# A change to a kernel

A Trainium2 kernel in raw Bass. Each change is traced through the code before it is run; then its result is given, and at the end why.

## The inputs

From the reference program:

~~~python
kernel_name = 'mk_metaformer_d2_conv_nchw96_r2_6967a9'
~~~

The reference program's inputs, by name, type and shape:

~~~text
x: float32 [4, 48, 64, 64]
L0_conv_in_w: float32 [96, 48]
L0_conv_in_b: float32 [96]
L0_conv_dw_w: float32 [96, 1, 3, 3]
L0_conv_dw_b: float32 [96]
L0_conv_x_proj_weight: float32 [4, 5, 96]
L0_conv_dt_projs_weight: float32 [4, 96, 3]
L0_conv_dt_projs_bias: float32 [4, 96]
L0_conv_A_logs: float32 [384, 1]
L0_conv_Ds: float32 [384]
L0_conv_ln_w: float32 [96]
L0_conv_ln_b: float32 [96]
L0_conv_out_w: float32 [48, 96]
L0_conv_out_b: float32 [48]
L0_ffn_W1: float32 [192, 48]
L0_ffn_b1: float32 [192]
L0_ffn_W2: float32 [48, 192]
L0_ffn_b2: float32 [48]
L1_conv_in_proj_w: float32 [192, 48]
L1_conv_conv2d_w: float32 [96, 1, 3, 3]
L1_conv_m_in_proj_w: float32 [192, 96]
L1_conv_m_conv1d_w: float32 [96, 1, 3]
L1_conv_m_conv1d_b: float32 [96]
L1_conv_m_x_proj_w: float32 [38, 96]
L1_conv_m_dt_proj_w: float32 [96, 6]
L1_conv_m_dt_proj_b: float32 [96]
L1_conv_m_A_log: float32 [96, 16]
L1_conv_m_D: float32 [96]
L1_conv_m_out_proj_w: float32 [96, 96]
L1_conv_out_proj_w: float32 [48, 96]
L1_ffn_W1: float32 [192, 48]
L1_ffn_b1: float32 [192]
L1_ffn_W2: float32 [48, 192]
L1_ffn_b2: float32 [48]
~~~

## The kernel

This version passes the check below. Parts that the changes do not touch are left out, as marked.

~~~python
from contextlib import ExitStack
import concourse.bass as bass
from concourse import mybir
F32 = mybir.dt.float32
BF16 = mybir.dt.bfloat16
F16 = mybir.dt.float16
F8 = mybir.dt.float8e5
ALU = mybir.AluOpType
ACT = mybir.ActivationFunctionType
B, C, H, W = 4, 48, 64, 64
T = H * W
DI = 96
K4 = 4
R0 = 3
NS = 16
R1 = 6
P = 128
J = DI // 32
ROWS = 8
CH = ROWS * W
NCH = T // CH
TC = 1024
# ... lines 23 to 29 stand in the diff
NCS = T // CS
LEAD = 4
def done(i):
# ... lines 33 to 42 stand in the diff
def clear_past(pool, past):
    for sem in past:
        pool.sem_clear(sem)
def bcast(ap, n):
    return ap.unsqueeze(1).broadcast_to([ap.shape[0], n, ap.shape[1]])
class Mem:
    def __init__(self, nc, scope, sems):
        self.nc, self.scope, self.sems = nc, scope, sems
    def sb(self, name, shape, dtype=F32):
        return self.scope.enter_context(self.nc.sbuf_tensor(name, shape, dtype))
    def ps(self, name, shape, dtype=F32):
        return self.scope.enter_context(self.nc.psum_tensor(name, shape, dtype))
    def sem(self, name):
        handle = self.nc.alloc_semaphore(name=name)
# ... lines 57 to 61 left out
class Weights:
    def __init__(self, nc, m, D, G, ps, ps_dt, ps_low):
        self.nc, self.D, self.G, self.ps_dt, self.ps_low = nc, D, G, ps_dt, ps_low
# ... lines 65 to 76 left out
        self.dtw = m.sb("dtw", [B * R0 + 1, J * K4 * P])
        self.dt_parts = [m.sb(f"dt_part{i}", [B * R0 + 1, J * K4 * P], BF16) for i in range(3)]
# ... lines 79 to 84 left out
        self.first = [(G["pack_norm"][:], D["pack_norm"])]
# ... lines 86 to 104 left out
    def act_alog(self, act):
        act.wait_ge(self.loaded, 16 * (len(self.loads) + J))
        for n in range(4):
            rows = slice(32 * n, 32 * n + 32)
            self.nc.scalar.activation(self.G["a1"][rows], self.R["l1_alog"][rows, :, n::4], ACT.Exp).then_inc(self.alog_exp, 1)
        self.nc.scalar.activation(self.G["ln1"][:], self.G["eps"][:, 2:3], ACT.Ln).then_inc(self.alog_exp, 1)
    def sp_first(self, sp):
        for dst, src in self.first:
# ... lines 113 to 124 left out
    def sp_scan(self, sp):
        sp.wait_ge(self.stored, 16 * 6)
        wdt, dtw0, loaded = self.G["scan_w"], self.D["dtw0"], self.G["scan_w_loaded"]
        for g, part in enumerate(W_PARTS):
            sp.dma_start(wdt[DTR * g:DTR * g + DTR].rearrange("r j k p -> r (j k p)"), dtw0[part, 0:DTR, :]).then_inc(loaded, 16)
# ... lines 130 to 142 left out
    def pool_shape(self, pool):
        nc, G, R, n = self.nc, self.G, self.R, 0
# ... lines 145 to 155 left out
        for j in range(J):
            rows = slice(32 * j, 32 * j + 32)
# ... lines 158 to 161 left out
            for first, at in ((2, 0), (0, NS)):
                nc.gpsimd.tensor_copy(G["wdt"][rows, DI + at:DI + at + NS].rearrange("p (g i) -> p g i", g=2),
                                      xbc[:, first:first + 2, :]).then_inc(self.shaped, 1)
            nc.gpsimd.tensor_copy(G["seld"][rows, :], R["ident"][rows, rows]).then_inc(self.shaped, 1)
        pool.wait_ge(self.shaped, 18)
        rows = slice(DI, P)
# ... lines 168 to 170 left out
    def pe_bias(self, pe):
        pe.wait_ge(self.loaded, 16 * (len(self.loads) + J))
        for j in range(J):
            last = self.nc.tensor.matmul(self.ps, self.out0[:, j, 0, :], self.lnb[:, j:j + 1],
                                         start=(j == 0), stop=(j == J - 1))
        last.then_inc(self.bias_mm, 1)
# ... lines 177 to 187 left out
    def dve_make(self, dve):
        nc, G, made, cast = self.nc, self.G, self.made, self.cast
# ... lines 190 to 197 left out
        nc.vector.tensor_tensor(G["out0_bias"][:], self.ps, self.outb[:], ALU.add).then_inc(made, 1)
# ... lines 199 to 210 left out
class Norm:
    def __init__(self, nc, m, G, tag, eps, q, sq, rs):
        self.nc, self.G, self.eps, self.q, self.sq, self.rs = nc, G, eps, q, sq, rs
        self.centred, self.squared, self.var, self.log, self.rstd = (
            m.sem(f"{tag}_{x}") for x in ("centred", "squared", "var", "log", "rstd"))
    def pe_centre(self, src, s):
        for p in range(2):
            last = self.nc.tensor.matmul(self.q[s][:, p, :], self.G["cmat"][:], src[:, p, :], start=True, stop=True)
        last.then_inc(self.centred, 1)
# ... lines 220 to 222 left out
    def pe_var(self, pe, i, s):
        pe.wait_ge(self.squared, i + 1)
        for p in range(2):
            last = self.nc.tensor.matmul(self.q[s][:, 2 + p, :], self.G["omat"][:], self.sq[s][:, p, :],
                                         start=True, stop=True)
        last.then_inc(self.var, 1)
    def act_rstd(self, act, i, s):
        act.wait_ge(self.var, i + 1)
        self.nc.scalar.activation(self.rs[s][:], self.q[s][:, 2:4, :], ACT.Ln,
                                  bias=self.G["eps"][:, self.eps:self.eps + 1]).then_inc(self.log, 1)
        act.wait_ge(self.log, i + 1)
        self.nc.scalar.activation(self.rs[s][:], self.rs[s][:], ACT.Exp, scale=-0.5).then_inc(self.rstd, 1)
# ... lines 235 to 240 left out
FFN_CHAIN = {"centre": 1.1, "square": 0.8, "var": 1.1, "rstd": 1.4, "quantise": 0.8, "hid0": 0.7, "hid16_0": 1.1,
             "hid1": 0.7, "hid16_1": 1.1, "hid8": 2.3, "out": 1.1, "out16": 0.8, "add": 1.3}
class Ffn:
    def __init__(self, nc, m, G, layer, q, sq, rs):
        self.nc, self.G, self.layer, self.q = nc, G, layer, q
# ... lines 246 to 251 left out
        self.x_ready, self.biased, self.hid8, self.out_mm, self.out16, self.outb, self.done = (
            m.sem(f"f{layer}_{x}") for x in ("x_ready", "biased", "hid8", "out_mm", "out16", "outb", "done"))
    def dve_quantise(self, dve, i, s):
        self.norm.dve_scale(dve, i, s, self.x8[s][:]).then_inc(self.x_ready, 1)
    def pe_hidden(self, pe, i, s, p):
# ... lines 257 to 262 left out
        for u in range(4):
            last = self.nc.tensor.matmul(self.q[s][0:DI, u, :], w1[:, u, :], self.x8[s][:, p, :],
                                         start=True, stop=True)
        last.then_inc(self.hid[p], 1)
    def act_hidden(self, act, i, s, p):
        act.wait_ge(self.hid[p], i + 1)
        self.nc.scalar.activation(self.h16[s][:, 4 * p:4 * p + 4, :], self.q[s][0:DI, :, :],
                                  ACT.Identity).then_inc(self.hid16[p], 1)
# ... lines 271 to 278 left out
    def dve_hidden(self, dve, i, s):
# ... lines 280 to 282 left out
        for half in range(2):
            self.nc.vector.tensor_scalar(h[:, :, half, :], h[:, :, half, :], b1[:, half:half + 1], 0.0,
                                         ALU.add, ALU.max).then_inc(self.biased, 1)
# ... lines 286 to 288 left out
    def pe_out(self, pe, i, s):
# ... lines 290 to 292 left out
        for p in range(2):
            for hf in range(2):
                for bl in range(2):
                    rows, u = slice(64 * bl, 64 * bl + 64), 2 * bl + hf
                    last = self.nc.tensor.matmul(self.q[s][rows, p, :], w2[:, u, rows], self.h8[s][:, 4 * p + u, :],
                                                 start=(hf == 0), stop=(hf == 1))
        last.then_inc(self.out_mm, 1)
    def act_out(self, act, i, s):
        act.wait_ge(self.out_mm, i + 1)
        self.nc.scalar.activation(self.o16[s][:], self.q[s][:, 0:2, :], ACT.Identity).then_inc(self.out16, 1)
    def dve_out(self, dve, i, s, x):
        b2 = self.G[f"b2_{self.layer}"]
        dve.wait_ge(self.out16, i + 1)
        self.nc.vector.tensor_scalar(self.o16[s][:], self.o16[s][:], b2[:, 0:1], None, ALU.add).then_inc(self.outb, 1)
        dve.wait_ge(self.outb, i + 1)
        self.nc.vector.tensor_tensor(x, x, self.o16[s][:], ALU.add).then_inc(self.done, 1)
# ... lines 309 to 322 left out
    sp.dma_start(tile, src[:, :, tokens(i, size)].rearrange("b d t -> d b t")).then_inc(sem, 16)
def store_dense(sp, dst, tile, i, sem, size=CH):
    sp.dma_start(dst[:, :, tokens(i, size)].rearrange("b d t -> d b t"), tile[:]).then_inc(sem, 16)
def load_pack(sp, tile, src, i, sem, size=CH):
    sp.dma_start(tile[:], src[:, :, tokens(i, size)].rearrange("j p t -> p j t")).then_inc(sem, 16)
def store_pack(sp, dst, tile, i, sem, size=CH):
    sp.dma_start(dst[:, :, tokens(i, size)].rearrange("j p t -> p j t"), tile[:]).then_inc(sem, 16)
def load_unpacked(sp, tile, src, i, sem, size=CH):
    for j in range(J):
        sp.dma_start(tile[32 * j:32 * j + 32, :, :],
                     src[j, :, tokens(i, size)].rearrange("(b d) t -> d b t", b=B)).then_inc(sem, 16)
def store_unpacked(sp, dst, tile, i, sem, size=CH):
    for j in range(J):
# ... lines 336 to 350 stand in the diff
    for name, length in chain.items():
# ... lines 352 to 382 stand in the diff
        self.low, self.acc = ([m.sb(f"{tag}_{n}{r}", [DI, CH]) for r in range(2)] for n in ("low", "acc"))
        self.inner_mm, self.low_out, self.pair_mm, self.tap, self.tapped = (
            m.sem(f"{tag}_{n}") for n in ("inner_mm", "low_out", "pair_mm", "tap", "tapped"))
    def lead_pe(self, pe):
        lead(pe, self.inner_mm, self.pair_mm)
    def lead_dve(self, dve):
        lead(dve, self.tap, self.tapped)
    def inner_of(self, pe, s, b, u):
        rows, at = (slice(0, C + 1), 2 * W) if b % 2 == 0 else (slice(64, CIN), W)
        pe.wait_ge(self.low_out, freed(u))
        self.nc.tensor.matmul(self.q1[b % 2][:], self.inner[rows, :], self.cv[s][rows, b, at:at + CH],
                              start=True, stop=True).then_inc(self.inner_mm, 1)
    def products(self, pe, s, b, u):
# ... lines 396 to 399 left out
        pe.wait_ge(self.tapped, freed(u))
        out = self.q[r][:].rearrange("d (r w) -> d r w", w=W)
        src = self.cv[s][0:CIN, b, 0:CH].rearrange("c (r w) -> c r w", w=W)
        for tap in (1, 0, 2):
            o, i = COLUMNS[tap]
            last = self.nc.tensor.matmul(out[:, :, o], self.pairs[:, tap, :], src[:, :, i], start=(tap == 1), stop=(tap == 2))
        last.then_inc(self.pair_mm, 1)
    def copy_low(self, act, b, u):
        act.wait_ge(self.inner_mm, done(u))
        act.wait_ge(self.tapped, freed(u))
        self.nc.scalar.activation(self.low[b % 2][:], self.q1[b % 2][:], ACT.Identity).then_inc(self.low_out, 1)
    def add_taps(self, dve, b, u):
# ... lines 412 to 415 left out
        for k, tap in enumerate((1, 0, 2)):
# ... lines 417 to 420 left out
            self.nc.vector.scalar_tensor_tensor(acc[:, :, o], low[:, :, i], self.taps[:, tap:tap + 1], before[:, :, o],
                                                ALU.mult, ALU.add).then_inc(self.tap if k < 2 else self.tapped, 1)
COLUMNS = ((slice(1, W), slice(0, W - 1)), (slice(0, W), slice(0, W)), (slice(0, W - 1), slice(1, W)))
# ... lines 424 to 430 left out
def front0_phase(nc, D, G, sems, past):
    with ExitStack() as scope:
# ... lines 433 to 439 left out
        def bank(s, half):
            return qn[s][0:DI, 2 * half:2 * half + 2, :].rearrange("d a t -> d (a t)")
# ... lines 442 to 468 left out
        def _(sp):
# ... lines 470 to 497 left out
            def store_bc(i):
# ... lines 499 to 501 left out
                for name, rows in (("dt0", slice(0, B * K4 * R0)), ("bc0", slice(64, DI))):
# ... lines 503 to 511 left out
            for i in range(NCH):
# ... lines 513 to 515 left out
                if i + 2 < NCH:
                    load_rows(i + 2)
                store_z(i)
                if i == NCH - 3:
                    weights.sp_store(sp)
                if i == NCH - 2:
                    weights.sp_scan(sp)
            store_bc(NCH - 1)
            for s in range(2):
                sp.wait_ge(stored[s], (NCH // 2) * nst)
        @block.tensor
        def _(pe):
            conv.lead_pe(pe)
            lead(pe, proj, norm.centred)
            pe.wait_ge(weights.consts, 16 * len(weights.first))
# ... lines 531 to 545 left out
            def project(u):
                i, b = u // B, u % B
                s = i % 2
                if b == 0:
                    pe.wait_ge(left, freed(i))
                pe.wait_ge(act_z, done(u))
                last = nc.tensor.matmul(q[s], G["l0_xproj"][:, b, :], z[s][:, b, :], start=(b == 0), stop=(b == B - 1))
                if b == B - 1:
                    last.then_inc(proj, 1)
# ... lines 555 to 559 left out
            for u in range(UNITS + 2):
# ... lines 561 to 564 left out
                if norm_at(u) is not None:
                    centre(norm_at(u))
                if norm_at(u - 1) is not None:
# ... lines 568 to 572 left out
        def _(act):
            act.preload_act_table_set(LOG_EXP_SET)
            lead(act, conv.low_out, act_z, hi, mid)
            weights.act_load(act)
            act.wait_ge(weights.consts, 16 * len(weights.first))
            def silu(u):
# ... lines 579 to 583 left out
                nc.scalar.activation(z[s][:, b, :], conv.acc[b % 2][:], ACT.Silu, bias=G["l0_dwb"][:, 0:1]).then_inc(act_z, 1)
            def split_hi(i):
# ... lines 586 to 588 left out
                nc.scalar.activation(bc[i % 2][:, 0, :], q[i % 2], ACT.Identity).then_inc(hi, 1)
            def split_mid(i):
                act.wait_ge(left, done(i))
                nc.scalar.activation(bc[i % 2][:, 1, :], rest[i % 2][:], ACT.Identity).then_inc(mid, 1)
# ... lines 593 to 598 left out
            act.preload_act_table_set(SILU_SET)
            act.wait_ge(weights.early_loaded, 16 * len(weights.early))
            for u in range(UNITS + 4):
# ... lines 602 to 609 left out
                if norm_at(u) is not None:
                    norm.act_square(act, norm_at(u), 0)
                if norm_at(u - 1) is not None:
                    act.preload_act_table_set(LOG_EXP_SET)
# ... lines 614 to 616 left out
                    act.preload_act_table_set(SILU_SET)
        @block.vector
        def _(dve):
            conv.lead_dve(dve)
            lead(dve, left, lo)
            def scale(n):
# ... lines 623 to 625 left out
            def taps(u):
                dve.wait_ge(act_z, freed(u))
# ... lines 628 to 636 left out
            for n in range(AHEAD):
                scale(n)
            weights.dve_conv(dve)
            for u in range(UNITS + 4):
                if norm_at(u - 2) is not None:
                    scale(norm_at(u - 2))
                if u < UNITS:
                    taps(u)
                if u >= 3 and (u - 3) % B == B - 1:
                    split_left((u - 3) // B)
                if u >= 4 and (u - 4) % B == B - 1:
                    split_lo((u - 4) // B)
                if u == PREPARE + 1:
                    weights.dve_make(dve)
def scan0_phase(nc, D, G, sems, past):
    with ExitStack() as scope:
        m = Mem(nc, scope, sems)
        z = [m.sb(f"b_z{r}", [P, T]) for r in range(2)]
        yrow, ycol = (m.sb(f"b_{n}", [P, T]) for n in ("yrow", "ycol"))
        dtx = [m.sb(f"b_dt{k}", [BIAS_ROW + 3, T], BF16) for k in range(K4)]
        bcx = m.sb("b_bc", [DI, T], BF16)
# ... lines 658 to 676 stand in the diff
        block = scope.enter_context(nc.Block())
        def seen(tile, col, piece, parts=1, part=0):
            size = T // NTC // parts
            start = piece * (T // NTC) + part * size
            if not col:
                return tile[:, start:start + size]
            return tile.rearrange("p (h w) -> p w h", h=H)[:, start // H:(start + size) // H, :]
        def seen_rows(tile, col, piece, v):
            if not col:
                return seen(tile, col, piece, TC // CH, v)
            start = (piece * TC + v * CH) // H
            return tile.rearrange("p (h w) -> p h w", h=H)[:, :, start:start + CH // H]
        def by_rows(ap, col):
            return ap.rearrange("p (w h) -> p h w", h=H) if col else ap
        def by_column(ap, col):
            return ap.rearrange("p (w h) -> p w h", h=H) if col else ap
        def half(i, v):
            return 2 * i + v + 1 + LEAD
        def in_order(back):
            return ((0, 1), (1, 0)) if back else ((0, 0), (1, 1))
        def adds_done(j, st):
            return (n - NTC) * j + max(0, st + 1 - NTC) + LEAD
        @block.sync
        def _(sp):
            def load_dt(k):
                for g, part in enumerate(X_PARTS):
                    sp.dma_start(dtx[k][DTR * g:DTR * g + DTR, :], D["dt0"][part, DTR * k:DTR * k + DTR, :]).then_inc(dt_loaded[k], 16)
                sp.dma_start(dtx[k][BIAS_ROW:BIAS_ROW + 3, :], D["ones"].broadcast_to([3, T])).then_inc(dt_loaded[k], 16)
            def load_z(j):
                sp.dma_start(z[j % 2][:], D["z0"][j]).then_inc(z_loaded[j % 2], 16)
            def store(j):
                for c in range(NTC):
                    piece = steps[3 * NTC + c][3]
                    sp.wait_ge(added, adds_done(j, 3 * NTC + c))
                    sp.nop(nofuse=True)
                    part = slice(piece * TC, piece * TC + TC)
                    sp.dma_start(D["y0"][j, :, part], yrow[:, part]).then_inc(y_stored, 16)
            sp.sem_inc(y_stored, 16 * NTC)
            load_dt(order[0][0])
            load_z(0)
            sp.dma_start(bcx[:], D["bc0"].rearrange("a r t -> (a r) t")).then_inc(bc_loaded, 16)
            for k, _, _ in order[1:]:
                load_dt(k)
            load_z(1)
            for j in range(J):
                if j + 2 < J:
                    sp.wait_ge(u_ready, j * n + n + LEAD)
                    load_z(j + 2)
                store(j)
            sp.wait_ge(y_stored, 16 * NTC * (J + 1))
            sp.nop(nofuse=True)
# ... lines 728 to 742 stand in the diff
                k, col, back, piece, first = steps[st]
                v = in_order(back)[o][1]
# ... lines 745 to 808 stand in the diff
                dve.wait_ge(b_mm, half(i, o))
                nc.vector.tensor_tensor(u[s][:, part], u[s][:, part], q_b[:], ALU.mult).then_inc(driven, 1)
            def scan(i, s, back, first):
                way = slice(None, None, -1) if back else slice(None)
                dve.wait_ge(driven, half(i, 1))
                dve.wait_ge(da_ready, done(i))
                dve.wait_ge(scanned, done(i - 1))
                dve.wait_ge(read, half(i - 2, 1))
                carried = 0.0 if first else h[1 - s][:, 0:1] if back else h[1 - s][:, TC - 1:TC]
                nc.vector.tensor_tensor_scan(h[s][:, way], q_a[s][:, way], u[s][:, way], carried,
                                             ALU.mult, ALU.add).then_inc(scanned, 1)
            def times_c(j, st, o):
                i, s, piece = j * n + st, st % 2, steps[st][3]
                v = in_order(steps[st][2])[o][1]
                part = slice(v * CH, v * CH + CH)
                dve.wait_ge(scanned, done(i))
                dve.wait_ge(c_mm, half(i, o))
                if st < NTC:
                    dve.wait_ge(merged, NTC * j + LEAD)
                    at = piece * TC + v * CH
                    nc.vector.tensor_tensor(ycol[:, at:at + CH], h[s][:, part], q_c[:], ALU.mult).then_inc(read, 1)
# ... lines 830 to 844 stand in the diff
            dve.wait_ge(a_loaded, 32)
# ... lines 846 to 855 stand in the diff
            clear_past(pool, past)
            def merge(j, m, c):
                rows = slice(c * TC // W, (c + 1) * TC // W)
                part = yrow[:, c * TC:c * TC + TC].rearrange("p (h w) -> p h w", w=W)
                if m == 0:
                    pool.wait_ge(y_begun, NTC * j + NTC)
                    pool.wait_ge(added, adds_done(j, 2 * NTC - 1))
                nc.gpsimd.tensor_tensor(part, part, ycol[:].rearrange("p (w h) -> p h w", w=W)[:, rows, :],
                                        ALU.add).then_inc(merged, 1)
            for i in range(J * n + 2):
                j, st = divmod(i, n)
                if j < J:
                    s = st % 2
# ... lines 869 to 877 stand in the diff
                    s = st % 2
                    k, col, back, piece, first = steps[st]
                    pool.wait_ge(read, half(i - 2, 1))
                    if not col:
                        m, odd = divmod(st - 2 * NTC, 2)
                        if odd == 0:
                            merge(j, m, steps[3 * NTC + m][3])
                        pool.wait_ge(merged, NTC * j + m + 1 + LEAD)
                    y = (yrow, ycol)[col][:, piece * TC:piece * TC + TC]
                    pool.wait_ge(added, adds_done(j, st - 1))
                    nc.gpsimd.tensor_tensor(y, y, g[s][:], ALU.add).then_inc(added, 1)
def load_cv_unit(eng, D, G, v, loaded):
    i, b = v // B, v % B
# ... lines 891 to 893 left out
    eng.dma_start(cva[0:C + 1, :], xpad[b, :, row:row + ROWS + 2, :].rearrange("c r w -> c (r w)")).then_inc(loaded, 16)
    eng.dma_start(cva[64:64 + C + 1, 0:CH],
                  xpad[b, :, row + 1:row + 1 + ROWS, :].rearrange("c r w -> c (r w)")).then_inc(loaded, 16)
    eng.dma_start(cvb[0:C + 1, :],
                  xpad[b, :, row + 2:row + 2 + ROWS, :].rearrange("c r w -> c (r w)")).then_inc(loaded, 16)
    eng.dma_start(cvb[64:64 + C + 1, :].rearrange("c (r w) -> c r w", w=W)[:, :, 0:W - 1],
                  xpad[b, :, row + 2:row + 2 + ROWS, 1:W]).then_inc(loaded, 16)
def back0_phase(nc, D, G, sems, past):
    with ExitStack() as scope:
# ... lines 903 to 918 left out
        def _(pool):
            for s in range(SLOTS):
                nc.gpsimd.memset(xin[s][:], 0.0).then_inc(zeroed, 1)
            lead(pool, sum_half, y_summed, sq_half, sq_summed)
# ... lines 923 to 926 left out
            def add_three(src, s, i, half, whole):
                nc.gpsimd.tensor_tensor(ys[s][:], src[s][:, 0, :], src[s][:, 1, :], ALU.add).then_inc(half, 1)
                pool.wait_ge(half, done(i))
                nc.gpsimd.tensor_tensor(ys[s][:], ys[s][:], src[s][:, 2, :], ALU.add).then_inc(whole, 1)
            def y_sum(pool, i, s):
                pool.wait_ge(loaded[s], dma_done(i, s, 48, SLOTS))
                pool.wait_ge(var, freed(i, SLOTS))
# ... lines 934 to 944 left out
        def _(sp):
# ... lines 946 to 948 left out
            def load(sp, i, s):
                sp.wait_ge(x1, freed(i, SLOTS))
# ... lines 951 to 970 left out
        def _(pe):
            lead(pe, mean, var, proj, norm.centred, ffn.norm.centred)
            def y_mean(pe, i, s):
                pe.wait_ge(y_summed, done(i))
                pe.wait_ge(xn_ready, freed(i, SLOTS))
# ... lines 976 to 979 left out
            def project(pe, i, s):
                pe.wait_ge(normed, done(i))
                for j in range(J):
                    for p in range(2):
                        rows = slice(64 * p, 64 * p + 64)
                        last = nc.tensor.matmul(q[s][:, 1 + 2 * p, :], G["out0"][rows, j, p, :], y[s][rows, j, :],
                                                start=(j == 0), stop=(j == J - 1))
                last.then_inc(proj, 1)
# ... lines 988 to 997 left out
        def _(act):
            act.preload_act_table_set(LOG_EXP_SET)
            lead(act, squared, log, rstd)
# ... lines 1001 to 1003 left out
            def y_rstd(act, i, s):
                act.wait_ge(var, done(i))
                nc.scalar.activation(yrs[s][:], q[s][:, 1, :], ACT.Ln, bias=G["eps"][:, 0:1]).then_inc(log, 1)
                act.wait_ge(log, done(i))
                nc.scalar.activation(yrs[s][:], yrs[s][:], ACT.Exp, scale=-0.5).then_inc(rstd, 1)
# ... lines 1009 to 1012 left out
        def _(dve):
            lead(dve, centred, normed, x1, xn_ready, ffn.done)
# ... lines 1015 to 1020 left out
            def add_x(dve, i, s):
                dve.wait_ge(proj, done(i))
                dve.wait_ge(stored[s], dma_done(i, s, 32, SLOTS))
                nc.vector.scalar_tensor_tensor(x[s][:], q[s][:, 1:4:2, :], G["out0_bias"][:, 0:1], xin[s][:], ALU.add,
                                               ALU.add).then_inc(x1, 1)
            def add(dve, i, s):
# ... lines 1027 to 1037 left out
def mid1_phase(nc, D, G, sems, past):
    with ExitStack() as scope:
# ... lines 1040 to 1055 left out
        q_a = m.ps("m_qa", [P, J, CH])
        q_c = m.ps("m_qc", [P, CH])
# ... lines 1058 to 1066 left out
        cv_loaded, gt_stored, dldu_stored, dlb_loaded, bt_loaded, y_stored = (
# ... lines 1068 to 1072 left out
        def exists(v):
            return 0 <= v < UNITS
# ... lines 1075 to 1078 left out
        def steps(k):
            return 0 <= k < 4 * UNITS
        @block.gpsimd
        def _(pool):
# ... lines 1083 to 1090 left out
            def drive(k):
                if not steps(k):
                    return
                u, n = divmod(k, 4)
                if n == 0:
                    pool.wait_ge(bt_loaded[u % 2], 64 * (u // 2 + 1))
                    pool.wait_ge(dlb_loaded[u % 2], 64 * (u // 2 + 1))
                if k >= 3:
                    pool.wait_ge(scanned, 3 * (k - 3) + 3)
                nc.gpsimd.tensor_tensor(ub[k % 3][:], dlb[u % 2][:, J:2 * J, :], bcast(bt[u % 2][:, n, :], J),
                                        ALU.mult).then_inc(ub_ready, 1)
            def conv_sum(v):
# ... lines 1103 to 1107 left out
                nc.gpsimd.tensor_tensor(acc[:], tp[0][:], tp[1][:], ALU.add).then_inc(summed, 1)
                pool.wait_ge(summed, 2 * v + 1)
                nc.gpsimd.tensor_tensor(acc[:], acc[:], tp[2][:], ALU.add).then_inc(summed, 1)
# ... lines 1111 to 1117 left out
            def du_of(v):
                if not exists(v):
                    return
                pool.wait_ge(delta, v + 1)
                nc.gpsimd.tensor_tensor(dldu[v % 2][:, 1, :], dldu[v % 2][:, 0, :], xm[v % 4][0:DI, :],
                                        ALU.mult).then_inc(du_ready, 1)
            def step(t, s, k):
                if s == 0:
                    rounding(t + 2)
                if s == 2:
                    du_of(t + 2)
                drive(k + 2)
                if s == 1:
                    conv_sum(t + 3)
            turns(step)
        @block.sync
        def _(sp):
# ... lines 1135 to 1140 left out
            def store_gate(v):
                if not exists(v):
                    return
                part, b = unit(v)
                sp.wait_ge(gt_ready, v + 1)
                sp.dma_start(D["gate1"][b, :, part], gt[v % 2][:]).then_inc(gt_stored[v % 2], 16)
# ... lines 1147 to 1177 left out
            def store_y(v):
                if not exists(v):
                    return
                part, b = unit(v)
                sp.wait_ge(y_ready, v + 1)
                sp.dma_start(D["y1"][b, :, part], yo[v % 2][:]).then_inc(y_stored[v % 2], 16)
            def step(t, s, k):
                if s == 0:
                    store_rows(t + 2)
                if s == 1:
                    store_y(t - 1)
                    if t + 6 >= 2:
                        load_cv(t + 6)
                if s == 2:
                    store_drive(t + 2)
                    store_gate(t + 4)
                if s == 3:
                    load_rows(t + 2)
                    load_drive(t + 2)
            turns(step)
            for r in range(2):
                sp.wait_ge(gt_stored[r], 16 * (UNITS // 2))
                sp.wait_ge(y_stored[r], 16 * (UNITS // 2))
        @block.tensor
        def _(pe):
# ... lines 1203 to 1226 left out
            def gate_of(v):
# ... lines 1228 to 1231 left out
                if v >= 2:
                    pe.wait_ge(delta, v - 1)
# ... lines 1234 to 1249 left out
            def dt_of(v):
                if not exists(v):
                    return
                pe.wait_ge(xm_ready, v + 1)
                if v == 0:
                    pe.wait_ge(zeroed, NZ)
                pe.wait_ge(gt_ready, min(v + 2, UNITS))
                nc.tensor.matmul(q_g[:], G["wdt"][:], xm[v % 4][:], start=True, stop=True).then_inc(dt_mm, 1)
            def c_of(k):
# ... lines 1259 to 1262 left out
                if k >= 1:
                    pe.wait_ge(read, k)
                nc.tensor.matmul(q_c[:], G["selc"][DI:P, 4 * n:4 * n + 4, :], bcr[u % 4][DI:P, :], start=True, stop=True).then_inc(c_mm, 1)
# ... lines 1266 to 1270 left out
            def add_up(k):
# ... lines 1272 to 1274 left out
                pe.wait_ge(read, k + 1)
                if n == 0 and u >= 1:
                    pe.wait_ge(y_ready, u)
                for j in range(J):
                    last = nc.tensor.matmul(q_y[32 * j:32 * j + 32, :], G["seld"][:], g[k % 2][:, j, :],
                                            start=(n == 0), stop=(n == 3))
                last.then_inc(added, 1)
            def step(t, s, k):
                if s == 0:
                    z_of(t + 3)
                    skip_of(t - 1)
                if s == 1:
                    conv_low(t + 4)
                    gate_of(t + 4)
                if s == 2:
                    u_of(t + 4)
                    dt_of(t + 3)
                if s == 3:
                    conv_pairs(t + 5)
                c_of(k)
                add_up(k - 1)
            turns(step)
        @block.scalar
        def _(act):
            def window(a, b):
# ... lines 1300 to 1312 left out
                if exists(b):
# ... lines 1314 to 1321 left out
                    nc.scalar.activation(xm[b % 4][0:DI, :], acc[:], ACT.Silu, bias=G["l1_c1b"][:, 0:1]).then_inc(xm_ready, 1)
                act.preload_act_table_set(LOG_EXP_SET)
            def u_of(v):
# ... lines 1325 to 1331 left out
                if v >= 4:
                    act.wait_ge(u_out, v - 3)
                    nc.scalar.activation(u1[r][:, 0:2], u1[(v - 4) % HIST][:, CH:CH + 2], ACT.Identity).then_inc(tail, 1)
# ... lines 1335 to 1337 left out
                nc.scalar.activation(u1[r][:, 2:2 + CH], q_m[:], ACT.Identity).then_inc(u_out, 1)
            def taps(v):
# ... lines 1340 to 1346 left out
                for k in range(3):
                    nc.scalar.activation(tp[k][:], u1[v % HIST][:, k:k + CH], ACT.Identity,
                                         scale=G["l1_c1w"][:, k:k + 1]).then_inc(taps_out, 1)
            def rows_out(v):
                if not exists(v):
                    return
                act.wait_ge(dt_mm, v + 1)
                if v >= 4:
                    act.wait_ge(c_mm, 4 * (v - 4) + 4)
                    act.wait_ge(brow_stored[v % 4], 16 * (v // 4))
                nc.scalar.activation(bcr[v % 4][DI:P, :], q_g[DI:P, :], ACT.Identity).then_inc(bc_out, 1)
            def small(v):
# ... lines 1359 to 1361 left out
                if v >= 1:
                    act.wait_ge(corr, 2 * v)
                    act.wait_ge(delta, v)
                act.wait_ge(dt_mm, v + 1)
                nc.scalar.activation(ab[:], q_g[0:DI, :], ACT.Abs).then_inc(soft, 1)
                act.wait_ge(soft, n + 1)
                nc.scalar.activation(ab[:], ab[:], ACT.Exp, scale=-1.0).then_inc(soft, 1)
            def log(v):
# ... lines 1370 to 1374 left out
                nc.scalar.activation(w[:], ab[:], ACT.Identity, bias=one).then_inc(soft, 1)
                nc.scalar.activation(ep[:], ab[:], ACT.Identity, bias=less).then_inc(soft, 1)
                act.wait_ge(soft, n + 3)
                nc.scalar.activation(wm[:], w[:], ACT.Identity, bias=minus_one).then_inc(soft, 1)
                nc.scalar.activation(lw[:], w[:], ACT.Ln).then_inc(soft, 1)
            def decay(k):
                if not steps(k):
                    return
                u, n = divmod(k, 4)
                if n == 0:
                    act.wait_ge(dlb_loaded[u % 2], 64 * (u // 2 + 1))
                for j in range(J):
                    if k >= 1:
                        act.wait_ge(scanned, 3 * (k - 1) + j + 1)
                    nc.scalar.activation(q_a[:, j, :], dlb[u % 2][:, j, :], ACT.Exp,
                                         scale=G["a1"][:, j, n:n + 1]).then_inc(da, 1)
            def keep(k):
                if not steps(k):
                    return
                act.wait_ge(scanned, 3 * k + 3)
                nc.scalar.activation(state[:, k % NS, :], h[k % 3][:, :, CH - 1], ACT.Identity).then_inc(kept, 1)
            def step(t, s, k):
                decay(k + 1)
                keep(k)
                if s == 1:
                    window(t + 4, t + 3)
                if s == 2:
                    u_of(t + 4)
                    small(t + 3)
                if s == 3:
                    log(t + 3)
                if s == 0:
                    rows_out(t + 2)
                    taps(t + 3)
            turns(step)
        @block.vector
        def _(dve):
            dve.wait_ge(zeroed, NZ)
            def scans(k):
# ... lines 1414 to 1416 left out
                if k >= 3:
                    dve.wait_ge(read, k - 2)
                    dve.wait_ge(kept, k - 2)
                for j in range(J):
                    dve.wait_ge(da, 3 * k + j + 1)
                    nc.vector.tensor_tensor_scan(h[k % 3][:, j, :], q_a[:, j, :], ub[k % 3][:, j, :],
                                                 state[:, k % NS, j:j + 1], ALU.mult, ALU.add).then_inc(scanned, 1)
            def times_c(k):
                if not steps(k):
                    return
                dve.wait_ge(scanned, 3 * k + 3)
                dve.wait_ge(c_mm, k + 1)
                if k >= 2:
                    dve.wait_ge(added, k - 1)
                nc.vector.tensor_tensor(g[k % 2][:], h[k % 3][:], bcast(q_c[:], J), ALU.mult).then_inc(read, 1)
            def outputs(v):
                if not exists(v):
                    return
                dve.wait_ge(added, 4 * v + 4)
                if v >= 2:
                    dve.wait_ge(y_stored[v % 2], 16 * (v // 2))
                nc.vector.tensor_tensor(yo[v % 2][:], q_y[:], sz[v % 5][:], ALU.mult).then_inc(y_ready, 1)
            def softplus(v):
# ... lines 1440 to 1444 left out
                nc.vector.scalar_tensor_tensor(dldu[v % 2][:, 0, :], q_g[0:DI, :], 0.0, lw[:], ALU.max, ALU.add).then_inc(delta, 1)
            def step(t, s, k):
                scans(k)
                if s == 1:
                    outputs(t - 1)
                times_c(k - 1)
                if s == 0:
                    softplus(t + 2)
            turns(step)
def back1_phase(nc, D, G, sems, past):
    with ExitStack() as scope:
# ... lines 1456 to 1470 left out
        def _(sp):
            for s in range(SLOTS):
                sp.sem_inc(stored[s], 32)
            def load(sp, i, s):
                sp.wait_ge(x3, freed(i, SLOTS))
# ... lines 1476 to 1490 left out
        def _(pe):
            lead(pe, inner, proj, ffn.norm.centred)
            def inner_proj(pe, i, s):
                pe.wait_ge(loaded[s], dma_done(i, s, 64, SLOTS))
                pe.wait_ge(ffn.done, freed(i, SLOTS))
                for b in range(B):
                    last = nc.tensor.matmul(q[s][0:DI, b, :], G["l1_mout"][:], y[s][:, b, :], start=True, stop=True)
                last.then_inc(inner, 1)
            def project(pe, i, s):
                pe.wait_ge(gated, done(i))
                for p in range(2):
                    for bl in range(2):
                        rows = slice(64 * bl, 64 * bl + 64)
                        last = nc.tensor.matmul(q[s][rows, p, :], G["l1_out"][:, bl, rows], y[s][:, 2 * p + bl, :],
                                                start=True, stop=True)
                last.then_inc(proj, 1)
# ... lines 1507 to 1517 left out
        def _(dve):
# ... lines 1519 to 1522 left out
            def add_x(dve, i, s):
                dve.wait_ge(proj, done(i))
                dve.wait_ge(stored[s], dma_done(i, s, 32, SLOTS))
                nc.vector.tensor_tensor(x[s][:], q[s][:, 0:2, :], xin[s][:], ALU.add).then_inc(x3, 1)
            def add(dve, i, s):
# ... lines 1528 to 1548 left out
def place(pack, name):
    at = 0
# ... lines 1551 to 1576 left out
def build(nc, D):
    for name, shape, dtype in SCRATCH:
        D[name] = nc.dram_tensor(f"scratch_{name}", shape, dtype, kind="Internal").ap()
    with ExitStack() as whole:
        G = {name: whole.enter_context(nc.sbuf_tensor(f"k_{name}", shape, dtype)) for name, shape, dtype in KEPT}
# ... lines 1582 to 1587 left out
        scan_ahead, ahead = ExitStack(), ExitStack()
# ... lines 1589 to 1591 left out
        for name in ("scan_w_loaded", "scan_a_loaded"):
            G[name] = nc.alloc_semaphore(name=f"b_{name}")
# ... lines 1594 to 1620 left out
def kernel(**inputs):
# ... lines 1622 to 1629 left out
    half = np.zeros((P, P), f32)
# ... lines 1631 to 1639 left out
    put["eps"] = np.tile(np.array([[1e-5, 1e-6, 1.0]], f32), (P, 1))
# ... lines 1641 to 1750 left out
~~~

## The check

Each version is built for the chip and then run in the instruction-level simulator with its race detector on. The run must end, and the outputs must be finite and agree with the reference within bounds. A version can fail by a data race, a semaphore race, a deadlock, NaN or inf, wrong values, a read of memory that it has not written, or a refusal by the build. The simulator fills memory that was never written with NaN and refuses most reads of bytes that still belong to an earlier tile. The race detector takes semaphore waits and drains, with what follows from them, as order. Queue order serves between TensorE's matmuls and transposes, except in the row-tile case below; on another engine it does not order a compute instruction's write after an earlier compute instruction's read, whatever the distance. It also counts as data races, when nothing orders them, two engines on one PSUM bank and 32-partition quadrant, reads included; two matmuls from different row tiles of one tiling mode into one bank and quadrant; and two Pool instructions in which different Q7 cores both read or both write the same 16 partitions, the cores being counted from each operand's start partition. A wait on an engine's compute instruction covers its earlier compute instructions. Most reads of SBUF or PSUM bytes last written under another tensor's name are refused, padding included.

## Change 1, to the kernel above

~~~diff
--- before.py
+++ after.py
@@ -23,7 +23,7 @@
 NTC = T // TC
 EPS5, EPS6 = 0, 1
 CIN = 113
-LOG_EXP_SET, LOG_SET, SILU_SET = "natural_log_exp_and_others", "natural_log", "silu_and_others"
+LOG_EXP_SET, SILU_SET, SOFTPLUS_SET = "natural_log_exp_and_others", "silu_and_others", "softplus"
 UNITS = NCH * B
 SLOTS = 4
 CS = 256
@@ -33,10 +33,7 @@
     return i + 1 + LEAD
 def freed(i, slots=2):
     return i + 1 - slots + LEAD
-RING = 4
-SCAN_LEAD = 3 * RING
-def scans_done(k, j):
-    return J * k + j + 1 + SCAN_LEAD
+DL = 4
 def lead(eng, *sems):
     for sem in sems:
         eng.sem_inc(sem, LEAD)
@@ -336,15 +333,11 @@
         sp.dma_start(dst[j, :, tokens(i, size)].rearrange("(b d) t -> d b t", b=B),
                      tile[32 * j:32 * j + 32, :, :]).then_inc(sem, 16)
 def in_flight(eng, *stages, slots=SLOTS, chunks=NCS):
-    def steps(i0, first, exists):
-        for c in first:
-            for ahead, stage in stages:
-                if exists(c + ahead):
-                    stage(eng, i0 + c + ahead, (c + ahead) % slots)
-    steps(0, range(-slots, 0), lambda i: i >= 0)
-    with eng.Fori(0, chunks // slots - 1) as turn:
-        steps(slots * turn, range(slots), lambda i: True)
-    steps(chunks - slots, range(slots), lambda i: i < slots)
+    for c in range(-slots, chunks):
+        for ahead, stage in stages:
+            i = c + ahead
+            if 0 <= i < chunks:
+                stage(eng, i, i % slots)
 def stages_of(chain, slots=SLOTS, **stages):
     turn = sum(chain.values()) / slots
     start, place = 0, {"load": (slots, 0.5 * turn)}
@@ -352,31 +345,8 @@
         place[name] = (slots - 1 - int(start // turn), start % turn)
         start += length
     return [(place[name][0], stage) for name, stage in sorted(stages.items(), key=lambda item: place[item[0]][1])]
-def chunk_pairs(eng, step):
-    with eng.Fori(0, NCH // 2 - 1) as pair:
-        for s in range(2):
-            step(2 * pair + s, s, True)
-    for s in range(2):
-        step(NCH - 2 + s, s, False)
 def dma_done(i, s, n, slots=2):
     return (i - s) * (n // slots) + n
-def over_pairs(eng, n, back, step):
-    def run(i0, parts, first=False, last=False):
-        for mth in parts:
-            def at(d):
-                c, part = divmod(mth + d, n)
-                return None if first and c < 0 or last and c >= 2 else (i0 + c, c % 2, part)
-            step(at)
-    run(0, range(back), first=True)
-    with eng.Fori(0, NCH // 2 - 1) as pair:
-        run(2 * pair, range(back, 2 * n + back))
-    run(NCH - 2, range(back, 2 * n + back), last=True)
-def take(*stages):
-    def step(at):
-        for d, stage in stages:
-            if at(-d) is not None:
-                stage(*at(-d))
-    return step
 class Conv:
     def __init__(self, nc, m, tag, pairs, inner, taps, cv, q, q1):
         self.nc, self.pairs, self.inner, self.taps, self.cv, self.q, self.q1 = nc, pairs, inner, taps, cv, q, q1
@@ -658,19 +628,21 @@
         wdt, a0, ds, w_loaded, a_loaded = (
             G[n] for n in ("scan_w", "scan_a", "scan_d", "scan_w_loaded", "scan_a_loaded"))
         dsum = m.sb("b_dsum", [P, J])
-        sp_l, dl, u, h, g = ([m.sb(f"b_{n}{s}", [P, TC]) for s in range(2)] for n in ("l", "dl", "u", "h", "g"))
+        dl = [m.sb(f"b_dl{s}", [P, TC]) for s in range(DL)]
+        u, h, g = ([m.sb(f"b_{n}{s}", [P, TC]) for s in range(2)] for n in ("u", "h", "g"))
         q_dt = m.ps("b_qdt", [P, TC])
         q_b, q_c = m.ps("b_qb", [P, CH]), m.ps("b_qc", [P, CH])
         q_a = [m.ps(f"b_qa{s}", [P, TC]) for s in range(2)]
-        (bc_loaded, y_begun, a_exp, a_ready, d_ready, dt_mm, b_mm, c_mm, absd, expd,
-         lnd, delta, da_ready, u_ready, driven, scanned, read, added, merged, y_stored) = (
+        (bc_loaded, y_begun, a_exp, a_ready, d_ready, dt_mm, b_mm, c_mm,
+         delta, da_ready, u_ready, driven, scanned, read, added, merged, y_stored) = (
             m.sem(f"b_{n}") for n in (
                 "bc_loaded", "y_begun", "a_exp", "a_ready", "d_ready",
-                "dt_mm", "b_mm", "c_mm", "absd", "expd", "lnd", "delta", "da_ready", "u_ready", "driven", "scanned",
+                "dt_mm", "b_mm", "c_mm", "delta", "da_ready", "u_ready", "driven", "scanned",
                 "read", "added", "merged", "y_stored"))
         order = [(1, 1, 0), (3, 1, 1), (0, 0, 0), (2, 0, 1)]
         steps = [(k, col, back, NTC - 1 - c if back else c, c == 0) for k, col, back in order for c in range(NTC)]
         n = len(steps)
+        last = J * n
         z_loaded = [m.sem(f"b_z_loaded{r}") for r in range(2)]
         dt_loaded = [m.sem(f"b_dt_loaded{k}") for k in range(K4)]
         nw = 16 * (len(W_PARTS) + 1)
@@ -728,15 +700,15 @@
         @block.tensor
         def _(pe):
             lead(pe, dt_mm, b_mm, c_mm)
-            def dt_of(j, st):
-                i, s = j * n + st, st % 2
+            def dt_of(i):
+                j, st = divmod(i, n)
                 k, col, back, piece, first = steps[st]
-                if st == 0:
+                if i == 0:
                     pe.wait_ge(w_loaded, nw)
                 if first:
                     pe.wait_ge(dt_loaded[k], 16 * (len(X_PARTS) + 1))
-                pe.wait_ge(delta, freed(i, 1))
                 for v in range(TC // CH):
+                    pe.wait_ge(delta, half(i - 1, v))
                     nc.tensor.matmul(by_rows(q_dt[:, v * CH:v * CH + CH], col), wdt[:, j, k, :],
                                      seen_rows(dtx[k][:], col, piece, v), start=True, stop=True).then_inc(dt_mm, 1)
             def spread(j, st, o, q, row, used, ready):
@@ -745,64 +717,68 @@
                 pe.wait_ge(used, half(j * n + st, o) - 1)
                 nc.tensor.matmul(by_rows(q[:], col), G["selbc0"][:, row + k, :],
                                  seen_rows(bcx[:], col, piece, v), start=True, stop=True).then_inc(ready, 1)
-            def turn(j, more):
-                for st in range(n + 1):
-                    for o in range(2):
-                        if st < n:
-                            spread(j, st, o, q_b, 0, driven, b_mm)
-                        if st > 0:
-                            spread(j, st - 1, o, q_c, K4, read, c_mm)
-                    if st + 2 < n:
-                        dt_of(j, st + 2)
-                    elif more and st < n:
-                        dt_of(j + 1, st + 2 - n)
-            dt_of(0, 0)
-            dt_of(0, 1)
+            def ahead(i, by):
+                if i + by < last:
+                    dt_of(i + by)
+            dt_of(0)
+            dt_of(1)
             pe.wait_ge(bc_loaded, 16)
-            for j in range(J - 1):
-                turn(j, True)
-            turn(J - 1, False)
+            for i in range(last + 1):
+                for o in range(2):
+                    if i < last:
+                        spread(i // n, i % n, o, q_b, 0, driven, b_mm)
+                    if i > 0:
+                        spread((i - 1) // n, (i - 1) % n, o, q_c, K4, read, c_mm)
+                    if o == 0 and i % 2 == 1:
+                        ahead(i, 2)
+                if i == 0:
+                    ahead(i, 2)
+                if i % 2 == 1:
+                    ahead(i, 3)
         @block.scalar
         def _(act):
             act.preload_act_table_set(LOG_EXP_SET)
-            lead(act, absd, expd, lnd, da_ready)
+            lead(act, delta, da_ready)
+            def delta_of(i):
+                s = i % DL
+                act.wait_ge(da_ready, freed(i, DL))
+                act.wait_ge(u_ready, freed(i, DL))
+                for v in range(TC // CH):
+                    part = slice(v * CH, v * CH + CH)
+                    act.wait_ge(dt_mm, half(i, v))
+                    nc.scalar.activation(dl[s][:, part], q_dt[:, part], ACT.Softplus).then_inc(delta, 1)
+            def decay(i):
+                j, k = i // n, steps[i % n][0]
+                act.wait_ge(delta, half(i, 1))
+                act.wait_ge(scanned, freed(i))
+                nc.scalar.activation(q_a[i % 2][:], dl[i % DL][:], ACT.Exp, scale=a0[:, j, k:k + 1]).then_inc(da_ready, 1)
+            def begin_y(j, c):
+                if c == 0:
+                    act.wait_ge(d_ready, 1)
+                    act.wait_ge(y_stored, 16 * NTC * j + 16 * NTC)
+                    act.wait_ge(z_loaded[j % 2], 16 * (j // 2) + 16)
+                piece = slice(c * TC, c * TC + TC)
+                nc.scalar.activation(yrow[:, piece], z[j % 2][:, piece], ACT.Identity, scale=dsum[:, j:j + 1]).then_inc(y_begun, 1)
             act.wait_ge(a_loaded, 32)
             nc.scalar.activation(a0[:], a0[:], ACT.Exp).then_inc(a_exp, 1)
+            act.preload_act_table_set(SOFTPLUS_SET)
+            delta_of(0)
+            delta_of(1)
             act.wait_ge(a_ready, 1)
-            for j in range(J):
-                for st in range(n + 1):
-                    if st > 0:
-                        i, s = j * n + st - 1, (st - 1) % 2
-                        act.wait_ge(delta, done(i))
-                        k = steps[st - 1][0]
-                        act.wait_ge(scanned, freed(i))
-                        nc.scalar.activation(q_a[s][:], dl[s][:], ACT.Exp, scale=a0[:, j, k:k + 1]).then_inc(da_ready, 1)
-                    if st < n:
-                        i, s = j * n + st, st % 2
-                        act.wait_ge(delta, freed(i))
-                        for v in range(TC // CH):
-                            part = slice(v * CH, v * CH + CH)
-                            act.wait_ge(dt_mm, half(i, v))
-                            nc.scalar.activation(sp_l[s][:, part], q_dt[:, part], ACT.Abs).then_inc(absd, 1)
-                        act.wait_ge(absd, half(i, 1))
-                        nc.scalar.activation(sp_l[s][:], sp_l[s][:], ACT.Exp, scale=-1.0).then_inc(expd, 1)
-                        act.wait_ge(expd, done(i))
-                        nc.scalar.activation(sp_l[s][:], sp_l[s][:], ACT.Ln, bias=G["eps"][:, 2:3]).then_inc(lnd, 1)
-                    if NTC <= st < 2 * NTC:
-                        if st == NTC:
-                            act.wait_ge(d_ready, 1)
-                            act.wait_ge(y_stored, 16 * NTC * j + 16 * NTC)
-                            act.wait_ge(z_loaded[j % 2], 16 * (j // 2) + 16)
-                        piece = slice((st - NTC) * TC, (st - NTC + 1) * TC)
-                        nc.scalar.activation(yrow[:, piece], z[j % 2][:, piece], ACT.Identity, scale=dsum[:, j:j + 1]).then_inc(y_begun, 1)
+            for i in range(0, last, 2):
+                act.preload_act_table_set(LOG_EXP_SET)
+                decay(i)
+                decay(i + 1)
+                if NTC <= i % n < 2 * NTC:
+                    begin_y(i // n, i % n - NTC)
+                    begin_y(i // n, i % n - NTC + 1)
+                if i + 2 < last:
+                    act.preload_act_table_set(SOFTPLUS_SET)
+                    delta_of(i + 2)
+                    delta_of(i + 3)
         @block.vector
         def _(dve):
-            lead(dve, delta, driven, scanned, read)
-            def delta_of(i, s):
-                dve.wait_ge(lnd, done(i))
-                dve.wait_ge(da_ready, freed(i))
-                dve.wait_ge(u_ready, freed(i))
-                nc.vector.scalar_tensor_tensor(dl[s][:], q_dt[:], 0.0, sp_l[s][:], ALU.max, ALU.add).then_inc(delta, 1)
+            lead(dve, driven, scanned, read)
             def drive(i, s, o, v):
                 part = slice(v * CH, v * CH + CH)
                 dve.wait_ge(u_ready, done(i))
@@ -830,15 +806,13 @@
                 else:
                     dve.wait_ge(added, adds_done(j, st - 2))
                     nc.vector.tensor_tensor(g[s][:, part], h[s][:, part], q_c[:], ALU.mult).then_inc(read, 1)
-            def turn(j, more):
+            def turn(j):
                 for st in range(n):
                     i, s = j * n + st, st % 2
                     for o, v in in_order(steps[st][2]):
                         drive(i, s, o, v)
                         if st > 0:
                             times_c(j, st - 1, o)
-                        if o == 0 and (st + 1 < n or more):
-                            delta_of(i + 1, 1 - s)
                     scan(i, s, steps[st][2], steps[st][4])
                 for o in range(2):
                     times_c(j, n - 1, o)
@@ -846,10 +820,8 @@
             nc.vector.reduce_sum(dsum[:], ds[:], mybir.AxisListType.X).then_inc(d_ready, 1)
             dve.wait_ge(a_exp, 1)
             nc.vector.tensor_scalar(a0[:], a0[:], -1.0, None, ALU.mult).then_inc(a_ready, 1)
-            delta_of(0, 0)
-            for j in range(J - 1):
-                turn(j, True)
-            turn(J - 1, False)
+            for j in range(J):
+                turn(j)
         @block.gpsimd
         def _(pool):
             lead(pool, u_ready, added, merged)
@@ -869,9 +841,9 @@
                     k, col, back, piece, first = steps[st]
                     if st == 0:
                         pool.wait_ge(z_loaded[j % 2], 16 * (j // 2) + 16)
-                    pool.wait_ge(delta, done(i))
+                    pool.wait_ge(delta, half(i, 1))
                     pool.wait_ge(scanned, freed(i))
-                    nc.gpsimd.tensor_tensor(by_column(u[s][:], col), by_column(dl[s][:], col),
+                    nc.gpsimd.tensor_tensor(by_column(u[s][:], col), by_column(dl[i % DL][:], col),
                                             seen(z[j % 2][:], col, piece), ALU.mult).then_inc(u_ready, 1)
                 j, st = divmod(i - 2, n)
                 if i >= 2 and st >= NTC:
~~~

### Trace

1. The hunks in order.
- Constants: `LOG_SET` goes, `SOFTPLUS_SET` comes. `RING`, `SCAN_LEAD` and `scans_done` go; `DL = 4` comes.
- `in_flight`: the `Fori` is unrolled into a Python loop over `c`.
- `chunk_pairs`, `over_pairs` and `take` are deleted.
- `scan0_phase` buffers: `sp_l` goes, `dl` grows from 2 to 4 slots, semaphores `absd`, `expd` and `lnd` go, `last = J * n`.
- PE: `dt_of(i)` waits on `delta` per half; one loop over `range(last + 1)` replaces `turn(j, more)`.
- ACT: `Softplus` writes `dl` straight from `q_dt`; `delta` moves to ACT with two increments per step; decays and deltas go in pairs.
- DVE: `delta_of` is removed; `turn(j)` keeps its closing `times_c` loop.
- Pool: waits `half(i, 1)` on `delta` and reads `dl[i % DL]`.

2. `in_flight`. With slots 4 and chunks 16, `c` runs -4..15 and stage `i = c + ahead` runs when 0 <= i < 16. The old form ran `range(-4, 0)` guarded below, three turns unguarded, then four guarded above. The order is the same, and the slot `i % 4` equals `(c + ahead) % 4`, since every `i0` is a multiple of 4. Whether deleted helpers have callers in omitted lines cannot be read here; no printed line calls them. This closes.

3. Space. Two `l` and two `dl` tiles of 4 KiB become four `dl` tiles of 4 KiB: no growth. PSUM is unchanged: `q_dt` 2 banks, `q_b` 1, `q_c` 1, `q_a` 4, making 8.

4. Could PE overwrite `q_dt` while ACT reads it? `dt_of` waits `pe.wait_ge(delta, half(i - 1, v))` before half v. ACT raises `delta` once per half, v = 0 then 1, after `lead(act, delta, da_ready)` has put 4 in it. For i = 0 the waits are 3 and 4, met by the lead. For i = 5, v = 1 the wait is 2*4+1+1+4 = 14, which is the second half of step 4. Each half of `q_dt` is 512 fp32, one bank, so no bank is shared. The `half(i - 1, v)` wait closes it.

5. Could `dl` be overwritten early? `delta_of(i)` waits `freed(i, DL)` = i + 1 on `da_ready` and `u_ready`. Less the lead this is i - 3 increments, so decay and the Pool product of step i - 4 are complete. Decay reads after `half(i, 1)` on `delta`, and Pool waits the same value. Both halves are written by then. Closed.

6. Operands and tables. `Softplus` on ACT reads PSUM fp32 and writes SBUF fp32, which is allowed. The Trainium skill's activation-table page warns that a function missing from the active set yields garbage silently; the set `"softplus"` is preloaded before each pair of deltas, and `LOG_EXP_SET` before each pair of `Exp`. The Trainium skill does not say whether a set of that name is shipped, so this stays a residual doubt.

7. `z`, `yrow` and `a0`. `load_z(j + 2)` waits for all 16 Pool products of j. The last needs `delta` of step 16j+15, issued on ACT after `begin_y` at e = 16j+4 and 16j+6, so ACT's reads of `z` are covered. `begin_y` waits for `y_stored` at c = 0 before writing `yrow`. `a_ready` precedes the first decay. Closed.

8. PE against ACT, first trips. PE issues dt 0 and dt 1, then i = 0 with dt 2. At i = 1, dt 3 needs delta(2), which follows decay 0 and 1, free by the lead on `scanned`. Then dt 4 needs delta(3), which needs only dt 3. At i = 3, dt 5 needs delta(4), behind decay(3), which needs scan(1); its `q_b` spreads were issued at i = 1. In general dt(i+2) at odd i needs scan(i-2), whose matmuls are already issued. The issue order is 3,4,5,6,...,47, each once. No cycle inside one j.

9. The j boundary. Formerly `turn(j)` ran `for st in range(n + 1)`, so at st = n PE issued both `q_c` spreads of step 15 with no `q_b` spread between. Now i = 16 does, in order: `q_b`(16, o=0), `q_c`(15, o=0), `q_b`(16, o=1), `q_c`(15, o=1). Does DVE's order allow that?

10. DVE's `turn(0)` ends with `for o in range(2): times_c(j, n - 1, o)`, and only then does `turn(1)` call `drive(16, ...)`. So the order is: scan(15), times_c(15, 0), times_c(15, 1), drive(16, 0).

11. The values at i = 16:
- `q_b`(16, 0) waits `driven` >= half(16, 0) - 1 = 36. That is lead 4 plus the 32 drives of j = 0. Met.
- `q_c`(15, 0) waits `read` >= half(15, 0) - 1 = 34, the 30 products of steps 0..14 plus 4. Met. `c_mm` becomes 4 + 30 + 1 = 35.
- `q_b`(16, 1) waits `driven` >= half(16, 1) - 1 = 32+1+1+4-1 = 37. That requires drive(16, 0).

12. DVE performs times_c(15, 0) with `c_mm` >= half(15, 0) = 35, met, subject to Pool's earlier adds. It then waits for times_c(15, 1): `dve.wait_ge(c_mm, half(i, o))` = 30+1+1+4 = 36. The 36th increment is `q_c`(15, 1), queued on PE behind `q_b`(16, 1). PE waits for `driven` 37, and its only source is DVE's drive(16, 0), behind times_c(15, 1). Can anything else raise `c_mm` or `driven`? `c_mm` is raised only by PE's spreads and its lead, `driven` only by `drive` and its lead. Both queues wait in order, so the cycle closes.

13. Why does the same interleaving work inside j? There DVE runs drive(st, o0), times_c(st-1, o0), drive(st, o1), times_c(st-1, o1), matching PE's b, c, b, c. Only the last step of a j differs, where DVE kept its separate tail loop. ACT and Pool cannot break the cycle, because neither raises these two semaphores.

14. Could an earlier race or wrong value come first? The removed DVE waits on `da_ready` and `u_ready` guarded only the `dl` writes, which moved to ACT with waits of their own. `scan` still waits on `da_ready`, and `drive` on `u_ready`. Nothing found before step 16.

15. Weighing. The cycle at i = 16 between PE (`driven` 37) and DVE (`c_mm` 36) is met on every schedule, on the first passage from j = 0 to j = 1. The unknown is the acceptance of the table set, which would surface at build. The forecast is a hang.

Verdict before the run: it deadlocks (chance of passing: 3 in 100).

### Result

The version deadlocked.

~~~text
DeadlockException: Deadlock detected!
simulate(): machine quiescent with 24 timeline(s) still parked — deadlock:
  core 0 I-1491: parked on SemWait { wait: SyncWait { sync_type: semaphore, id: 158, ant_name: Some("b_added"), wait_mode: sem_ge_imm, wait_value: Some(16), wait_reg: None }, receive_overhead_ns: 0 }
  core 0 I-1736: parked on SemWait { wait: SyncWait { sync_type: semaphore, id: 155, ant_name: Some("b_driven"), wait_mode: sem_ge_imm, wait_value: Some(37), wait_reg: None }, receive_overhead_ns: 29 }
  core 0 I-2319: parked on SemWait { wait: SyncWait { sync_type: semaphore, id: 149, ant_name: Some("b_dt_mm"), wait_mode: sem_ge_imm, wait_value: Some(43), wait_reg: None }, receive_overhead_ns: 8 }
[cut]
~~~

## Trying a fix

Step 12 found this: I-1736, parked on `b_driven` 37, is PE's `q_b`(16, 1), ahead of the `q_c`(15, 1) that DVE needs. The message is cut before DVE's entry. At each j boundary PE must issue both `q_c` spreads first, matching DVE's tail loop.

~~~diff
--- before.py
+++ after.py
@@ -725,8 +725,11 @@
             pe.wait_ge(bc_loaded, 16)
             for i in range(last + 1):
+                if i > 0 and i % n == 0:
+                    for o in range(2):
+                        spread(i // n - 1, n - 1, o, q_c, K4, read, c_mm)
                 for o in range(2):
                     if i < last:
                         spread(i // n, i % n, o, q_b, 0, driven, b_mm)
-                    if i > 0:
+                    if i % n > 0:
                         spread((i - 1) // n, (i - 1) % n, o, q_c, K4, read, c_mm)
                     if o == 0 and i % 2 == 1:
~~~

At i = 16, 32 and 48 PE issues both `q_c` spreads, needing `read` only from DVE's tail, before the next `q_b`. Each spread is still issued once, so counts and space stay. At i = 17 `dt_of(19)` needs delta(18), already reachable. What remains is a fault hidden behind step 16, or values from `Softplus` outside the bounds; both look less likely than a pass. Chance of passing: 84 in 100.

The patched version passed the check.

The run confirms the cure under the simulator; the patched version was not run on a chip. "PE must issue both `q_c` spreads first" is too strong: letting DVE alternate across the boundary would also do. "`read` only from DVE's tail" is false for `q_c`(15, 0), whose wait of 34 is met by times_c(14, 1). Given up: `q_b`(16, 0) no longer goes ahead of the last two `q_c` spreads of `j` = 0.

## Why change 1 failed

Two in-order queues that wait on each other need compatible orders at a block boundary as well as inside it. The old PE `turn(j, more)` emitted both last `q_c` spreads before the next `q_b`, which matched DVE's tail loop; the flattened PE loop dropped that. The Trainium skill's page on hangs names unsatisfiable waits as a cause, so a chip would hang too (not run).

The trace in hindsight. Steps 9 to 12 decided it, and they hold. Step 6's "residual doubt" about the name `"softplus"` is settled for this build and simulator, since the failing version ran and the patched version keeps that line. Step 2 left open callers of the deleted helpers in omitted lines; the patched version builds and passes without them. Step 14's finding of nothing earlier agrees with a run that reached step 16, and the patched version's pass shows no further fault behind the boundary.

To carry over. When one engine's per-block loop is flattened into a single software pipeline, write out both engines' order at the block boundary: a drain left at the end of a block on the consumer can wait behind the producer's first work for the next block.
